# A change to a kernel

A Trainium2 kernel in raw Bass. Each change is traced through the code before it is run; then its result is given, and at the end why.

## The inputs

From the reference program:

~~~python
kernel_name = 'mk_gps_d2_gnn_r32_1842f0'
~~~

The reference program's inputs, by name, type and shape:

~~~text
x: float32 [625, 1024]
src: int32 [10625]
dst: int32 [10625]
edge_weight: float32 [10625]
L0_gnn_W: float32 [1024, 1024]
L0_mix_gamma1: float32 [1024]
L0_mix_beta1: float32 [1024]
L0_mix_wq: float32 [1024, 16, 64]
L0_mix_wk: float32 [1024, 16, 64]
L0_mix_wv: float32 [1024, 16, 64]
L0_mix_wo: float32 [16, 64, 1024]
L0_mix_w1: float32 [1024, 128]
L0_mix_b1: float32 [128]
L0_mix_w2: float32 [128, 1024]
L0_mix_b2: float32 [1024]
L0_ffn_gate_w: float32 [1024, 8]
L0_ffn_gate_up_w: float32 [8, 1024, 128]
L0_ffn_down_w: float32 [8, 64, 1024]
L1_gnn_rms_w: float32 [1024]
L1_gnn_W_down: float32 [1024, 256]
L1_gnn_Wl: float32 [256, 256]
L1_gnn_Wr: float32 [256, 256]
L1_gnn_att: float32 [4, 64]
L1_gnn_W_up: float32 [256, 1024]
L1_mix_Wq: float32 [1024, 1024]
L1_mix_Wk: float32 [1024, 1024]
L1_mix_Wv: float32 [1024, 1024]
L1_mix_Wo: float32 [1024, 1024]
L1_mix_bo: float32 [1024]
L1_mix_proj: float32 [266, 64]
L1_ffn_gate_w: float32 [16, 1024]
L1_ffn_We1: float32 [16, 511, 1024]
L1_ffn_be1: float32 [16, 511]
L1_ffn_We3: float32 [16, 511, 1024]
L1_ffn_be3: float32 [16, 511]
L1_ffn_We2: float32 [16, 1023, 512]
L1_ffn_be2: float32 [16, 1023]
L1_ffn_Ws1: float32 [1023, 1024]
L1_ffn_bs1: float32 [1023]
L1_ffn_Ws3: float32 [1023, 1024]
L1_ffn_bs3: float32 [1023]
L1_ffn_Ws2: float32 [1023, 1024]
L1_ffn_bs2: float32 [1023]
~~~

## The kernel

This version passes the check below. Parts that the changes do not touch are left out, as marked.

~~~python
from contextlib import ExitStack
import concourse.bass as bass
from concourse import mybir
F32 = mybir.dt.float32
BF16 = mybir.dt.bfloat16
F32R = mybir.dt.float32r
F16 = mybir.dt.float16
I32 = mybir.dt.int32
ACT = mybir.ActivationFunctionType
ALU = mybir.AluOpType
AX = mybir.AxisListType
P = 128
N = 625
T = 5
R = N // T
D = 1024
K = D // P
HALF = 512
HEADS, DH = 16, 64
EB = 85
# ... lines 21 to 23 left out
HID = GH * GD
NE0, FF0 = 8, 64
NE1, INTER = 16, 512
SLOTS_W = 6
BLK, SMALL = 128, 64
# ... lines 29 to 33 left out
class Steps:
    def __init__(self, sem):
        self.sem, self.n = sem, 0
    def mark(self, ins, by=1):
# ... lines 38 to 40 left out
class Router:
    def __init__(self, sb, scope, name, ne):
        self.p = sb(name + "_p", [R, T, ne], scope=scope)
        self.left = sb(name + "_left", [R, T, ne], scope=scope)
        self.key = sb(name + "_key", [R, T, ne], scope=scope)
        self.hot = sb(name + "_hot", [R, 2, T, ne], scope=scope)
        self.hit = sb(name + "_hit", [R, T, ne], scope=scope)
        self.w = sb(name + "_w", [R, T, ne], scope=scope)
        self.top = sb(name + "_top", [R, 2, T], scope=scope)
        self.sum = sb(name + "_sum", [R, T], scope=scope)
        self.pick = sb(name + "_pick", [R, T], scope=scope)
        self.rank = sb(name + "_rank", [R, ne], scope=scope)
class Ring:
    def __init__(self, banks, filled, emptied):
        self.banks, self.filled, self.emptied = banks, filled, emptied
        self.made = self.taken = 0
    def produce(self, pe):
        if self.made >= len(self.banks):
            pe.wait_ge(self.emptied, self.made - len(self.banks) + 1)
        self.made += 1
        return self.banks[(self.made - 1) % len(self.banks)]
    def consume(self, eng):
        self.taken += 1
        eng.wait_ge(self.filled, self.taken)
        return self.banks[(self.taken - 1) % len(self.banks)]
    def wait_empty(self, eng):
        if self.made:
            eng.wait_ge(self.emptied, self.made)
class Weights:
    def __init__(self, ring, loaded):
        self.ring, self.loaded = ring, loaded
        self.sources, self.slot_of, self.issued, self.taken, self.freed = [], [], 0, 0, []
    def loads(self, slot, n):
        return self.slot_of[:n].count(slot)
    def issue(self, sp, until=None):
        while self.issued < (len(self.sources) if until is None else until):
            n, src = self.issued, self.sources[self.issued]
            slot = self.slot_of[n]
            if self.loads(slot, n):
                last = max(m for m in range(n) if self.slot_of[m] == slot)
                if last >= len(self.freed):
                    break
                sp.wait_ge(*self.freed[last])
            sp.dma_start(self.ring[:, slot, 0:src.shape[1]], src).then_inc(self.loaded[slot], 16)
            self.issued += 1
    def free(self, sem, value):
        self.freed.append((sem, value))
    def take(self, pe):
        slot = self.slot_of[self.taken]
# ... lines 90 to 95 stand in the diff
    ctx = ExitStack()
    with ctx:
        def sem(name):
            return ctx.enter_context(nc.semaphore(name))
        def sb(name, shape, dt=F32, scope=ctx):
            return scope.enter_context(nc.sbuf_tensor(name, shape, dt))
# ... lines 102 to 115 left out
        wring = sb("wring", [P, SLOTS_W, 4096])
# ... lines 117 to 126 left out
        banks = [ctx.enter_context(nc.psum_tensor(f"bank{i}", [P, HALF], F32)) for i in range(8)]
        d_filled, d_emptied = sem("d_filled"), sem("d_emptied")
        s_filled, s_emptied = sem("s_filled"), sem("s_emptied")
        dring = Ring(banks[0:4], d_filled, d_emptied)
        sring = Ring(banks[4:8], s_filled, s_emptied)
        wt = Weights(wring, [sem(f"weights_in_{i}") for i in range(SLOTS_W)])
# ... lines 133 to 139 left out
        wt.sources = (
            [a["L0_W"][i] for i in range(2)] + [a["L0_wq"][i] for i in range(2)]
            + [a["L0_wk"][i] for i in range(2)] + [a["L0_wv"][i] for i in range(2)]
            + [a["L0_wo"][i] for i in range(2)] + [a["L0_mlp"]]
            + [a["L0_gate_up"][i] for i in range(2)] + [a["L0_down"]]
            + [a["L1_gnn_in"]]
# ... lines 146 to 151 left out
        wt.slot_of = ([0, 1, 2, 3, 0, 1, 2, 3, 2, 3, 0, 2, 3, 4, 5] + [n % 3 for n in range(MIX_LOADS, FFN_LOADS)]
                      + [3])
# ... lines 154 to 202 left out
        def pe_transposes(pe, src, chunks=K):
            for k in range(chunks):
# ... lines 205 to 208 left out
                ins.then_inc(ring.filled, 1)
            for g in range(chunks // 4):
# ... lines 211 to 215 left out
                ins.then_inc(ring.filled, 1)
# ... lines 217 to 230 left out
        def pe_turn(pe, src, t, ready):
            pe.wait_ge(normed.sem, ready)
            for g, ring in ((0, dring), (1, sring)):
# ... lines 234 to 236 left out
                ins.then_inc(ring.filled, 1)
# ... lines 238 to 245 left out
        def keep_turned_norm(eng, ring, parity, i, put):
            bank = ring.consume(eng)
            if i < 4:
                put(ln1_t[:, 2 * i + parity, 0:4 * R], bank[:, 0:4 * R], 2 * i + parity).then_inc(ring.emptied, 1)
# ... lines 250 to 270 left out
        def pe_wait_evacuated(pe):
            dring.wait_empty(pe)
            sring.wait_empty(pe)
        def pe_gemm_rows(pe, act_t, halves=2, chunks=K, beside=None, before=None):
            for h in range(halves):
                w = wt.take(pe)
                for t in range(T):
                    if before:
                        before(h * T + t)
                    bank = dring.produce(pe)
                    for k in range(chunks):
                        ins = pe.matmul(bank[0:R, :], act_t[:, k, tok(t)], w[:, k * HALF:(k + 1) * HALF],
                                        start=(k == 0), stop=(k == chunks - 1))
                    ins.then_inc(d_filled, 1)
                    if t == T - 1:
                        wt.free(dring.filled, dring.made)
                    if beside:
                        beside(h * T + t)
        def pe_gemm_cols(pe, act_t, halves=2, chunks=K, ring=dring, beside=None):
            for h in range(halves):
                w = wt.take(pe)
                for m in range(4):
                    for at, n in TOKEN_PIECES:
                        bank = ring.produce(pe)
                        for k in range(chunks):
                            ins = pe.matmul(bank[:, 0:n], w[:, k * HALF + m * P:k * HALF + (m + 1) * P],
                                            act_t[:, k, at:at + n], start=(k == 0), stop=(k == chunks - 1))
                        ins.then_inc(ring.filled, 1)
                    if beside:
                        beside(h, m)
                wt.free(ring.filled, ring.made)
        def pe_gemm_slot(pe, act_t, chunks):
            w = wt.take(pe)
            for h in range(2):
                for t in range(T):
                    bank = dring.produce(pe)
                    for k in range(chunks):
                        ins = pe.matmul(bank[0:R, :], act_t[:, k, tok(t)],
                                        w[:, k * D + h * HALF:k * D + (h + 1) * HALF],
# ... lines 310 to 315 stand in the diff
                    yield t, slice(h * HALF, (h + 1) * HALF), dring.consume(v)[0:R, :]
        def cols_tiles(eng, halves=2, ring=dring):
            for m in range(4 * halves):
                for at, n in TOKEN_PIECES:
                    yield m, slice(at, at + n), ring.consume(eng)[:, 0:n]
# ... lines 321 to 327 left out
        def as_turned(flat):
            return flat[:, 0:K * N].rearrange("p (k n) -> p k n", n=N)
        def as_rows(flat):
            return flat[0:R, 0:T * D].rearrange("r (t d) -> r t d", d=D)
        ln1_t = turned_a
        l0 = scope()
        CH_B = 5
        CHUNKS, CHUNK = EB // CH_B, CH_B * R
        eq_buf = sb("eq_buf", [P, CHUNK + D], scope=l0)
        eq, eq_part = eq_buf[0:R, 0:CHUNK], eq_buf[0:R, CHUNK:2 * CHUNK]
        bcast = eq_buf[0:R, CHUNK:CHUNK + D]
# ... lines 339 to 342 left out
        zeros = eq_buf[:, 0:HALF]
        upper = wring[:, 4:6, :].rearrange("p s c -> p (s c)")
        upper_at = [0]
        def above(floats, rows=R):
            upper_at[0] += floats
            return upper[0:rows, upper_at[0] - floats:upper_at[0]]
        support = above(T * D).rearrange("r (t d) -> r t d", d=D)
        rows_b = above(4 * CHUNK, P).rearrange("p (s k c) -> p s k c", s=2, k=2)
# ... lines 351 to 353 left out
        edge_sums = above(2 * EB).rearrange("r (b k) -> r b k", k=2)
        edge_at = above(EB).bitcast(I32)
        spare_row = above(1, P)
        spare_f = above(1)
# ... lines 358 to 364 stand in the diff
        tokens_in = [sem(f"tokens_in_{t}") for t in range(T)]
        x_in = tokens_in
        ints_in, ids_made, ids_out = sem("ints_in"), Steps(sem("ids_made")), sem("ids_out")
        tables_clear, rows_in = sem("tables_clear"), [sem("rows_in_0"), sem("rows_in_1")]
        chunk_made, dd = sem("chunk_made"), Steps(sem("dd"))
        added = [sem("added_0"), sem("added_1")]
        pairs_in = [sem("pairs_in_0"), sem("pairs_in_1")]
        pairs_summed, pairs_out, adj_turned = sem("pairs_summed"), sem("pairs_out"), sem("adj_turned")
# ... lines 373 to 378 stand in the diff
        vplus = flat_d[0:R, :].rearrange("r (t h d) -> r t h d", t=T, h=HEADS)
        l0.close()
        STAB = 0.001
# ... lines 382 to 387 stand in the diff
            @block.tensor
            def _(pe):
                pe.wait_ge(pool_step.sem, 1)
                pe_keep_busy(pe, 46)
# ... lines 392 to 399 left out
                def turn_norm(n):
                    if n == TURN_NORM_AT:
                        pe.wait_ge(normed.sem, 2 * T)
                    if TURN_NORM_AT <= n < TURN_NORM_AT + 5:
                        i = n - TURN_NORM_AT
                        for parity, ring in ((0, dring), (1, sring)):
                            bank = ring.produce(pe)
                            for j in range(4):
                                t, k = (j, 2 * i + parity) if i < 4 else (4, 4 * parity + j)
                                ins = pe.transpose(bank[:, tok(j)], ln1[:, t, k * P:(k + 1) * P], ident[0:R, 0:R])
                            ins.then_inc(ring.filled, 1)
                def beside(n):
                    turn_next(n)
                    turn_norm(n)
                pe_gemm_rows(pe, xn_t, before=wait_tile, beside=beside)
                pe.wait_ge(d_emptied, dring.made - 1)
# ... lines 416 to 425 stand in the diff
                    for t in range(T):
                        ins = pe.matmul(bank[:, 0:PAIR], kp[:, t, p * P:(p + 1) * P],
                                        vplus[:, t, 2 * p:2 * p + 2, :].rearrange("r h d -> r (h d)"),
                                        start=(t == 0), stop=(t == T - 1))
                    ins.then_inc(d_filled, 1)
                pe_wait_evacuated(pe)
                for t in range(T):
                    for p0, n in GROUPS:
                        bank = dring.produce(pe)
                        for p in range(p0, p0 + n):
                            ins = pe.matmul(bank[0:R, (p - p0) * PAIR:(p - p0 + 1) * PAIR], q_t[:, p, tok(t)],
                                            kvs[:, p, :], start=True, stop=True)
                        ins.then_inc(d_filled, 1)
                pe_wait_evacuated(pe)
                pe_transposes(pe, kp)
                pe_wait_evacuated(pe)
                def turn_adjacency(n):
# ... lines 443 to 446 left out
                    weights = pairs[:, t % 2, 0, :].rearrange("r (n k) -> r n k", k=2)[:, :, 0]
# ... lines 448 to 456 left out
            def _(pool):
# ... lines 458 to 468 left out
                for b in range(EB):
                    if b % CH_B == 0:
                        pool.wait_ge(chunk_made, b // CH_B + 1)
                    if b == 12 * CH_B:
                        pool.wait_ge(d_filled, marks["s1_read"][0] + 1)
                        pool.memset(vplus[:, :, :, DH:DH + 1], 1.0).then_inc(mix_set, 1)
                    if b == (CHUNKS - 1) * CH_B:
                        pool.memset(kvs, 0.0).then_inc(mix_set, 1)
# ... lines 477 to 481 left out
                def load_pairs(t):
                    for k in range(2):
                        pool.dma_start(pairs[:, t % 2, k, :],
                                       tables_d[k][0:N * N, :].rearrange("(d s) k -> d (s k)", s=N)[tok(t), :])\
                            .then_inc(pairs_in[t % 2], 16)
# ... lines 487 to 491 left out
                for t in range(T):
                    pool.wait_ge(pairs_in[t % 2], 32 * (t // 2 + 1))
# ... lines 494 to 496 left out
                    pool.dma_start(pairs_d[tok(t), :], pairs[:, t % 2, 0, :]).then_inc(pairs_out, 16)
# ... lines 498 to 501 left out
            def dve_ids(v):
                def step(ins):
                    ids_made.mark(ins)
                    after(v, ids_made)
                v.wait_ge(ints_in, 64)
# ... lines 507 to 519 left out
            def dve_chunk(v, c):
# ... lines 521 to 524 left out
                v.wait_ge(rows_in[c % 2], 32 * (c // 2 + 1))
# ... lines 526 to 545 left out
            def _(v):
                def copy(o, i):
                    return v.tensor_copy(o, i)
# ... lines 549 to 565 left out
                for n in range(2 * T):
                    t, cols = n % T, slice(n // T * HALF, (n // T + 1) * HALF)
                    v.tensor_copy(support[:, t, cols], dring.consume(v)[0:R, :]).then_inc(d_emptied, 1)
                    if n + 2 < T:
                        keep_turned_rows(v, dring, 0, xn_t, n + 2, copy)
# ... lines 571 to 587 left out
                        dve_chunk(v, n - 2)
                for n, (m, cols, bank) in enumerate(cols_tiles(v)):
                    v.tensor_scalar(q_t[:, m, cols], bank, 0.0, STAB, ALU.max, ALU.add).then_inc(d_emptied, 1)
                    if n == 0:
# ... lines 592 to 604 stand in the diff
                    v.tensor_copy(kvs[0:DH, p, 0:DH + 1], bank[0:DH, 0:DH + 1])
                    v.tensor_copy(kvs[DH:P, p, DH + 1:PAIR], bank[DH:P, DH + 1:PAIR]).then_inc(d_emptied, 1)
                for t in range(T):
                    for p0, n in GROUPS:
# ... lines 609 to 612 left out
                        v.tensor_tensor(kp[:, t, hs.start * DH:hs.stop * DH].rearrange("r (h d) -> r h d", d=DH),
                                        bank[:, :, 0:DH], den[:, hs].unsqueeze(2).to_broadcast([R, 2 * n, DH]),
                                        ALU.mult).then_inc(d_emptied, 1)
                evac_transposes(v, dring, 0, ln1_t, lambda o, i, k: v.tensor_copy(o, i))
                def keep_adjacency(n):
# ... lines 618 to 620 left out
                    v.tensor_copy(adj_t[:, 0:4, tok(t)], dring.consume(v)[0:R, 0:4 * R].rearrange("r (s n) -> r s n", n=R))\
                        .then_inc(d_emptied, 1)
                    v.tensor_copy(adj_t[:, 4, tok(t)], dring.consume(v)[0:R, 0:R]).then_inc(d_emptied, 1)
                dve_add_to_res(v, beside=keep_adjacency)
            @block.scalar
            def _(s):
                def load_rows(c):
                    for k, row in enumerate((pid_d, a["edge_w"])):
                        s.dma_start(rows_b[:, c % 2, k, :], row[:, c * CHUNK:(c + 1) * CHUNK].to_broadcast([P, CHUNK]))\
                            .then_inc(rows_in[c % 2], 16)
# ... lines 631 to 634 left out
                s.dma_start(ints[0:EB, 0:R], a["src_rows"]).then_inc(ints_in, 16)
                s.dma_start(ints[0:EB, P:P + R], a["dst_rows"]).then_inc(ints_in, 16)
                s.dma_start(ints[0:R, 2 * P:2 * P + EB], a["src"]).then_inc(ints_in, 16)
                s.dma_start(ints[0:R, 3 * P:3 * P + EB], a["dst"]).then_inc(ints_in, 16)
                def copy(o, i):
                    return s.activation(o, i, ACT.Copy)
                for t in range(T):
                    act_tile_root(s, t)
                    if t == 1:
                        for kept in range(2):
                            keep_turned_rows(s, sring, 1, xn_t, kept, copy)
                    if t == 2:
                        s.wait_ge(ids_made.sem, 4)
                        s.dma_start(pid_d.rearrange("o (b e) -> (o b) e", e=R), floats[0:EB, 0:R]).then_inc(ids_out, 16)
                for t in range(2, T):
                    keep_turned_rows(s, sring, 1, xn_t, t, copy)
                    if t == 2:
                        s.wait_ge(ids_out, 16)
                        load_rows(0)
                        load_rows(1)
                        act_ln_root(s)
                s.wait_ge(consts_in, 32)
                for i in range(5):
                    next_rows((2 + i,))
# ... lines 659 to 664 stand in the diff
                for t in range(T):
                    for r0, n in ((0, 112), (112, R - 112)):
                        sp.dma_start(support[r0:r0 + n, t, :], a["x"][t * R + r0:t * R + r0 + n, :]).then_inc(x_in[t], 16)
                    if t == 1:
                        wt.issue(sp, until=1)
# ... lines 670 to 675 left out
                wt.issue(sp, until=10)
                sp.wait_ge(pairs_out, 16 * T)
                sp.wait_ge(adj_turned, T)
                wt.issue(sp, until=13)
        mid_t = eq_buf[:, 0:N]
# ... lines 681 to 693 left out
        def spare(name, shape, scope=None):
# ... lines 695 to 698 left out
            flat = wring[0:shape[0], 5, spare_at[0] - size:spare_at[0]]
# ... lines 700 to 704 left out
        x_t, rows = turned_a, as_rows(flat_c)
# ... lines 706 to 726 left out
        def pe_turn_logits(pe, made, bank, flat):
            pe.wait_ge(d_emptied, made)
            for t in range(0, T, 2):
                rows = P if t < T - 1 else SMALL
# ... lines 731 to 733 left out
        def dve_keep_logits(v, flat):
            bank = dring.consume(v)
            for odd in range(2):
                rows, n = slice(odd * SMALL, (odd + 1) * SMALL), (T + 1 - odd) // 2 * R
                ins = v.tensor_copy(flat[rows, 0:n], bank[rows, 0:n])
            ins.then_inc(d_emptied, 1)
        def dve_top2(v, r, ne, call):
            def step(ins):
                dve_step.mark(ins)
                after(v, dve_step)
# ... lines 744 to 747 left out
            v.tensor_tensor(r.p[:], bank, per_row(r.top[:, 0, :]), ALU.subtract).then_inc(d_emptied, 1)
# ... lines 749 to 754 left out
            left = r.p
            for n in range(2):
# ... lines 757 to 761 left out
                if n == 0:
                    step(v.scalar_tensor_tensor(out=r.left[:], in0=r.hot[:, 0, :, :], scalar=-4.0, in1=r.p[:],
                                                op0=ALU.mult, op1=ALU.add))
                    left = r.left
# ... lines 766 to 789 left out
        def carve(floats, rows=R):
# ... lines 791 to 808 left out
        sums = context_flat[:, 0:N]
# ... lines 810 to 833 left out
        def logits_of(v, first):
# ... lines 835 to 841 left out
            v.tensor_reduce(
                logit[:, first:first + GB, :].rearrange("r b h -> r (b h)"),
                lrelu.rearrange("r b (h d) -> r (b h) d", d=GD), AX.X, ALU.add).then_inc(logits_made, 1)
# ... lines 845 to 882 left out
        counts = [flat[:, 0:2 * N].rearrange("r (n k) -> r n k", k=2) for flat in (lrelu_flat, wring[0:R, 2, 2048:])]
# ... lines 884 to 901 left out
        negs_made, ratio_set, features_set = sem("negs_made"), sem("ratio_set"), sem("features_set")
        CH = ((0, MC), (MC, MC), (2 * MC, M - 2 * MC))
        RATIO, EPS_F = float(M) ** -0.5, 1e-4
        UNITS, Q_LAG = HEADS * T, T
# ... lines 906 to 913 stand in the diff
        WEIGH_AT = {2: 0, 3: 1, 5: 2, 6: 3, 7: 4}
        UP_AT = {6: 0, 7: 1, 8: 2, 9: 3}
        def add_up(v, t):
            after(v, dve_step)
# ... lines 918 to 927 left out
        with nc.Block() as block:
            @block.tensor
            def _(pe):
                def agg_tile(n):
                    h, t = agg_order[n]
                    bank = dring.produce(pe)
                    for s in range(T):
                        ins = pe.matmul(bank[0:R, :], adj_t[:, s, tok(t)], support[:, s, h * HALF:(h + 1) * HALF],
# ... lines 936 to 941 left out
                pe_wait_evacuated(pe)
# ... lines 943 to 1029 left out
                def ends(h, m):
# ... lines 1031 to 1033 left out
                    for t in range(T):
                        bank = dring.produce(pe)
                        for side in range(2):
                            for k in range(2):
                                at = K * HID + side * 2 * HID + k * HID
# ... lines 1039 to 1101 left out
                pe_wait_evacuated(pe)
                for u in range(UNITS + Q_LAG + 3):
# ... lines 1104 to 1117 left out
                    if 0 <= k < UNITS:
# ... lines 1119 to 1122 left out
                        at = (t * HEADS + h) * (DH + 1)
                        for c, (m0, m) in enumerate(CH):
                            ins = pe.matmul(banks[4 + h % 2][0:m, c * WIDE:(c + 1) * WIDE], kf[:, k % 2, m0:m0 + m],
                                            v1_flat[:, at:at + WIDE], start=(t == 0 and c == 0), stop=(t == T - 1),
                                            skip_group_check=True)
                        ins.then_inc(hsem["k_used"], 1)
                    q = u - Q_LAG - 3
                    if 0 <= q < UNITS:
# ... lines 1131 to 1136 left out
                        at = t * (DH + 1)
                        for c, (m0, m) in enumerate(CH):
                            ins = pe.matmul(banks[6 + h % 2][0:R, at:at + 2 * (DH + 1)], qf_t[0:m, q % 2, c, :],
                                            context[0:m, h % 2, c, :], start=(c == 0), stop=(c == 2),
                                            skip_group_check=True)
# ... lines 1142 to 1156 left out
                pe_wait_evacuated(pe)
# ... lines 1158 to 1180 left out
                def up_product(t):
                    if t == 0:
                        up.append(wt.take(pe))
                    pe.wait_ge(s_emptied, gat_marks["rows", t])
# ... lines 1185 to 1202 left out
            def _(pool):
                pool_rank(pool, router, NE0, rank_made)
                pool.memset(no_edge[:], NO_EDGE).then_inc(fills_set, 1)
                for t in range(T):
                    pool.wait_ge(normed.sem, LN_MLP + t + 1)
                    pool.dma_start(res[:, t, :], a["x"][tok(t), :], accum_op=ALU.add).then_inc(x_added[t], 16)
# ... lines 1209 to 1228 left out
            def _(v):
# ... lines 1230 to 1238 left out
                def copy(o, i):
                    return v.tensor_copy(o, i)
# ... lines 1241 to 1252 left out
                for kind, n in tile_order:
# ... lines 1254 to 1261 left out
                    v.tensor_tensor(kp[:, n % T, half], bank, bcast[:, half], ALU.add).then_inc(d_emptied, 1)
# ... lines 1263 to 1324 left out
                for n, (at, cols) in enumerate(TOKEN_PIECES):
                    if n == 1:
                        keep_turned_rows(v, dring, 0, x1_t, T - 1, copy)
                    for m in range(2):
                        bank = dring.consume(v)
                        v.tensor_copy(down_t[:, m, at:at + cols], bank[:, 0:cols]).then_inc(d_emptied, 1)
# ... lines 1331 to 1361 left out
                def keep_sums(side):
                    v.wait_ge(squares_used, 4 * side + 4)
                    for n, (at, cols) in enumerate(TOKEN_PIECES):
                        v.tensor_copy(sums[:, at:at + cols], banks[SUMS_BANK[side] + n][:, 0:cols]).then_inc(sums_kept, 1)
# ... lines 1366 to 1374 left out
                for n in range(2 * T):
                    t, cols = n % T, slice(n // T * HALF, (n // T + 1) * HALF)
                    if n == 2 * T - 1:
                        bank = dring.consume(v)[0:R, 0:HEADS]
                        v.tensor_tensor(neg_k[:], neg_k[:], bank.unsqueeze(1).to_broadcast([R, T, HEADS]),
                                        ALU.subtract).then_inc(d_emptied, 1)
                        v.wait_ge(d_emptied, dring.taken)
                        v.sem_inc(negs_made, 1)
                    h0 = cols.start // DH
                    v.tensor_copy(v1[:, t, h0:h0 + HALF // DH, 0:DH],
                                  dring.consume(v)[0:R, :].rearrange("r (h d) -> r h d", d=DH)).then_inc(d_emptied, 1)
                    if n < KMAX_TILES:
                        for u in range(n * KMAX_U, (n + 1) * KMAX_U):
                            product = dring.consume(v)
                            h, t_key = kmax_unit(u)
                            v.tensor_reduce(kmax[:, t_key, h:h + 1], product[0:R, 0:M], AX.X, ALU.max)\
# ... lines 1391 to 1395 left out
                    if n == KMAX_TILES - 1:
                        keep_sums(1)
                        v.wait_ge(d_emptied, dring.taken)
                        v.tensor_reduce(hmax[:], kmax[:].rearrange("r t h -> r h t"), AX.X, ALU.max).then_inc(maxima_made, 1)
                    if n == KMAX_TILES:
                        bank = dring.consume(v)
                        dve_step.mark(v.tensor_reduce(gmax[:], bank[0:HEADS, 0:R], AX.X, ALU.max))
# ... lines 1403 to 1405 left out
                            .then_inc(maxima_made, 1)
                        keep_negs(neg_q)
                    if n in V_GROUP_AT:
                        for _ in edge_logits(v, V_GROUP_AT[n]):
# ... lines 1410 to 1416 stand in the diff
                        pair = top[:, t, h - 1:h + 1]
                        v.tensor_scalar(pair, pair, -1.0, None, ALU.mult).then_inc(tops_made, 1)
                def find_tops(t):
# ... lines 1420 to 1424 left out
                for u in range(UNITS + Q_LAG + 4):
                    q = u - Q_LAG
                    if 0 <= q < UNITS:
                        h, t = q // T, q % T
                        v.wait_ge(hsem["q_prod"], q + 1)
                        dve_step.mark(v.tensor_reduce(q_top[:, q % 2, 0:1], banks[1 + q % 2][0:R, 0:M], AX.X, ALU.max))
                        after(v, dve_step)
                        v.tensor_tensor(q_top[:, q % 2, 1:2], neg_q[:, t, h:h + 1], q_top[:, q % 2, 0:1],
                                        ALU.subtract).then_inc(hsem["q_top_made"], 1)
                    q = u - Q_LAG - 3
                    if 0 <= q < UNITS and q % T == T - 1:
                        h = q // T
                        v.wait_ge(hsem["q_used"], q + 1)
                        rows_o = banks[6 + h % 2][0:R, 0:T * (DH + 1)].rearrange("r (t d) -> r t d", d=DH + 1)
# ... lines 1439 to 1444 left out
                    if 0 <= k < UNITS and k % T == T - 1:
# ... lines 1446 to 1449 left out
                        for c, (m0, m) in enumerate(CH):
                            ins = v.tensor_copy(context[0:m, h % 2, c, 0:DH + 1],
                                                banks[4 + h % 2][0:m, c * WIDE:c * WIDE + DH + 1])
                        ins.then_inc(hsem["ctx_copied"], 1)
                    if u in LATE_STEP_AT:
                        next(late, None)
                for _ in late:
                    pass
# ... lines 1458 to 1464 stand in the diff
                    for h in range(GH):
                        if h % 2 == 0:
                            v.wait_ge(exps_made, 2 * t + h // 2 + 1)
                        soft.mark(v.tensor_tensor_reduce(probs[:, t % 2, h, :], probs[:, t % 2, h, :],
# ... lines 1469 to 1474 left out
                for n, (t, cols, bank) in enumerate(rows_tiles(v)):
# ... lines 1476 to 1491 left out
            def _(s):
# ... lines 1493 to 1501 left out
                def copy(o, i):
                    return s.activation(o, i, ACT.Copy)
# ... lines 1504 to 1519 left out
                def keep_hidden(t):
                    s.activation(x_t[:, 0:4, tok(t)], sring.consume(s)[:, 0:4 * R].rearrange("p (k r) -> p k r", k=4),
                                 ACT.Copy).then_inc(s_emptied, 1)
# ... lines 1523 to 1542 left out
                for buf in (q1_t, k1_t):
                    for m, cols, bank in cols_tiles(s, ring=sring):
                        s.activation(buf[:, m, cols], bank, ACT.Copy, scale=DN).then_inc(s_emptied, 1)
# ... lines 1546 to 1590 left out
                def keep_turned(t):
                    for a in range(T):
                        s.activation(probs_t[:, t % 2, a, :, :], sring.consume(s)[0:R, 0:GH * R]
                                     .rearrange("r (h d) -> r h d", h=GH), ACT.Copy).then_inc(s_emptied, 1)
                def keep_rows(t):
                    s.activation(gat_t[:, :, tok(t)], sring.consume(s)[:, 0:2 * R].rearrange("p (k r) -> p k r", k=2),
                                 ACT.Copy).then_inc(s_emptied, 1)
# ... lines 1598 to 1621 left out
            def _(sp):
# ... lines 1623 to 1636 left out
                for r0, n in ((0, 112), (112, R - 112)):
                    for table, at in ((xl_d, 0), (xr_d, HID)):
                        sp.dma_start(table.rearrange("(t p) d -> p t d", p=R)[r0:r0 + n],
                                     xlr[r0:r0 + n, :, at:at + HID]).then_inc(scratch_out, 16)
# ... lines 1641 to 1647 left out
                def load_split(to, rows, done):
                    for r0, n in ((0, 112), (112, R - 112)):
                        sp.dma_start(to[r0:r0 + n], rows[r0:r0 + n]).then_inc(done, 16)
# ... lines 1651 to 1693 left out
        def turn_big(pe, first=bank_ta, second=bank_tb):
            for bank, k0, filled in ((first, 0, ta_filled), (second, 4, tb_filled)):
# ... lines 1696 to 1698 left out
                ins.then_inc(filled, 1)
# ... lines 1700 to 1711 left out
        def gather(pool, to, index, done):
            pool.indirect_dma_start(out=to[:], out_offset=None, in_=xn3_d,
                                    in_offset=bass.IndirectOffsetOnAxis(ap=index, axis=0)).then_inc(done, 16)
# ... lines 1715 to 1720 left out
        earlier = sb("earlier", [P, P], scope=s12)
        before = sb("before", [R, T + 1, NE1], scope=s12)
# ... lines 1723 to 1745 left out
        def load_expert(sp, expert, m, slot):
            sp.dma_start(wring[:, slot, :], expert_rows[bass.ds(expert * 3 + m, 1), :, :]
                         .rearrange("m p c -> (m p) c")).then_inc(wt.loaded[slot], 16)
        with nc.Block() as block:
            @block.tensor
            def _(pe):
                def count_hits():
                    pe.wait_ge(hits_made, 1)
                    bank = dring.produce(pe)
                    flat = "r t e -> r (t e)"
# ... lines 1756 to 1788 left out
            def _(v):
                def step(ins):
                    dve_step.mark(ins)
                    after(v, dve_step)
                def per_row(x):
                    return x.unsqueeze(2).to_broadcast([R, T, NE1])
                def copy(o, i):
                    return v.tensor_copy(o, i)
# ... lines 1797 to 1904 left out
                v.tensor_reduce(upper_half[:], ident[:, SMALL:], AX.X, ALU.add).then_inc(places_made, 1)
# ... lines 1906 to 1912 left out
            def _(s):
                def copy(o, i):
                    return s.activation(o, i, ACT.Copy)
# ... lines 1916 to 2020 left out
        slots = wring[0:R].rearrange("p s c -> p (s c)")
# ... lines 2022 to 2025 left out
        mixed, summed = picks[:, 0], picks[:, 1]
# ... lines 2027 to 2031 left out
        S, TIMES, WT, DOT, E, ROOT, INV, A, Y0, C, TMP, HALVES, S3, T3, INNER, LAST = (
            slice(0, 2), slice(2, 4), slice(4, 6), 6, 7, 8, 9, 10, 11, slice(12, 14), 14, slice(15, 17), 17, 18, 19,
            20)
# ... lines 2035 to 2056 left out
        with nc.Block() as block:
# ... lines 2058 to 2076 left out
            def _(pe):
                pe_wait_evacuated(pe)
                def weights(slot, i):
                    pe.wait_ge(wt.loaded[slot], 16 * i + 16 * (SLOT_LOADS[slot] + 1))
# ... lines 2081 to 2122 left out
                def first_block():
                    pe.wait_ge(small_picked, 1)
                    small_product(weights(4, -1), 0)
                    small_product(weights(5, -1), 1).then_inc(gu_filled, 1)
# ... lines 2127 to 2137 left out
                def routed(i, first):
# ... lines 2139 to 2154 left out
                    small_product(weights(4, i), 1).then_inc(gu_filled, 1)
# ... lines 2156 to 2196 left out
            def _(v):
                def small_hidden(k):
                    v.wait_ge(biases_spread, 2 * k + 1)
                    v.wait_ge(gu_filled, k + 1)
                    for half in range(2):
                        rows = slice(half * SMALL, (half + 1) * SMALL)
# ... lines 2203 to 2214 left out
                def small_rows_out(k):
                    v.wait_ge(os_filled, k + 1)
                    for half in range(2):
                        rows = slice(half * SMALL, (half + 1) * SMALL)
                        at = 2 * INTER + half * HALF
# ... lines 2220 to 2261 left out
                def step(ins):
                    tail.mark(ins)
                    after(v, tail)
# ... lines 2265 to 2302 left out
                def finish(t, cols):
# ... lines 2304 to 2307 left out
                t1, t2 = (small[:, TIMES.start + n, :] for n in range(2))
# ... lines 2309 to 2347 left out
                whole, left, right = slice(0, D), slice(0, HALF), slice(HALF, D)
# ... lines 2349 to 2376 left out
                last = slice(4, 5)
# ... lines 2378 to 2385 left out
                v.scalar_tensor_tensor(out=res[:, 4, right], in0=tail_banks[5][0:R, :], scalar=small[:, INV, last],
                                       in1=res[:, 4, right], op0=ALU.mult, op1=ALU.add).then_inc(res_done, 1)
# ... lines 2388 to 2533 left out
            def _(sp):
# ... lines 2535 to 2561 left out
                sp.dma_start(wring[:, 0, :], a["L1_Ws2"][0]).then_inc(wt.loaded[0], 16)
                sp.wait_ge(u_filled, turns * 2)
                sp.dma_start(wring[:, 1, :], a["L1_Ws2"][1]).then_inc(wt.loaded[1], 16)
# ... lines 2565 to 2588 left out
def arrays_of(x, src, dst, edge_weight, **w):
# ... lines 2590 to 2626 left out
    slots = [e.reshape(NE1, -1, P, e.shape[2]).transpose(0, 2, 1, 3).reshape(NE1, P, 4096) for e in (e1, e3, e2)]
# ... lines 2628 to 2645 left out
~~~

## The check

Each version is built for the chip and then run in the instruction-level simulator with its race detector on. The run must end, and the outputs must be finite and agree with the reference within bounds. A version can fail by a data race, a semaphore race, a deadlock, NaN or inf, wrong values, a read of memory that it has not written, or a refusal by the build. The simulator fills memory that was never written with NaN and refuses most reads of bytes that still belong to an earlier tile. The race detector takes semaphore waits and drains, with what follows from them, as order. Queue order serves between TensorE's matmuls and transposes, except in the row-tile case below; on another engine it does not order a compute instruction's write after an earlier compute instruction's read, whatever the distance. It also counts as data races, when nothing orders them, two engines on one PSUM bank and 32-partition quadrant, reads included; two matmuls from different row tiles of one tiling mode into one bank and quadrant; and two Pool instructions in which different Q7 cores both read or both write the same 16 partitions, the cores being counted from each operand's start partition. A wait on an engine's compute instruction covers its earlier compute instructions. Most reads of SBUF or PSUM bytes last written under another tensor's name are refused, padding included.

## Change 1, to the kernel above

~~~diff
--- before.py
+++ after.py
@@ -90,6 +90,21 @@
         pe.wait_ge(self.loaded[slot], 16 * (self.loads(slot, self.taken) + 1))
         self.taken += 1
         return self.ring[:, slot, :]
+class Seven:
+    FILLS = ("last_left", "p1_0", "p1_1", "last_right", "p2_0", "p2_1", "p7_0", "p7_1", "p6_0", "p6_1",
+             "p4_0", "p4_1", "p5_0", "p5_1", "p3_0", "p3_1")
+    STEPS = ("s3", "s1_early", "s2", "t3", "t2", "t4", "s1", "u2_0", "u3_0", "u2_1", "u3_1", "t1", "s4",
+             "c21_0", "c21_1", "c22_0", "c22_1", "c12_0", "c12_1")
+    COPIES = ("c_left", "p1_0", "p1_1", "c_right", "c11_0", "c11_1")
+    def __init__(self, n, filled, stepped, copied):
+        self.filled, self.stepped, self.copied = filled, stepped, copied
+        self.fill_from, self.step_from, self.copy_from = (n * len(x) for x in (self.FILLS, self.STEPS, self.COPIES))
+    def copy(self, name):
+        return self.copy_from + self.COPIES.index(name) + 1
+    def fill(self, name):
+        return self.fill_from + self.FILLS.index(name) + 1
+    def step(self, name):
+        return self.step_from + self.STEPS.index(name) + 1
 def tok(t):
     return slice(t * R, (t + 1) * R)
 def gps_kernel(nc, a, out):
@@ -310,6 +325,94 @@
                                         start=(k == 0), stop=(k == chunks - 1))
                     ins.then_inc(d_filled, 1)
             wt.free(dring.filled, dring.made)
+        seven_sems = sem("seven_filled"), sem("seven_stepped"), sem("seven_copied")
+        X, W, Y, Z = (4, 5), (0, 1), (6, 7), (2, 3)
+        def pe_gemm_seven(pe, x, f, sums, free_banks):
+            left = wt.take(pe)
+            def tile(bank, at, weights, k0, done, start=True):
+                for k in range(4):
+                    ins = pe.matmul(banks[bank][0:R, :], at(k), weights[:, (k0 + k) * HALF:(k0 + k + 1) * HALF],
+                                    start=start and k == 0, stop=k == 3, skip_group_check=not start)
+                if done:
+                    ins.then_inc(f.filled, 1)
+            def rows(k0, t):
+                return lambda k: x[:, k0 + k, tok(t)]
+            def summed(n, p):
+                return lambda k: sums[n][:, k, tok(p)]
+            def until(name):
+                pe.wait_ge(f.stepped, f.step(name))
+            def last(bank, weights):
+                for k in range(K):
+                    ins = pe.matmul(banks[bank][0:R, :], x[:, k, tok(T - 1)], weights[:, k * HALF:(k + 1) * HALF],
+                                    start=(k == 0), stop=(k == K - 1))
+                ins.then_inc(f.filled, 1)
+            last(Y[1], left)
+            for p in range(2):
+                tile(X[p], rows(0, p), left, 0, True)
+            right = wt.take(pe)
+            last(Y[0], right)
+            free_banks()
+            for p in range(2):
+                pe.wait_ge(f.copied, f.copy(f"p1_{p}"))
+                tile(X[p], rows(4, p), left, 4, True, start=False)
+            until("t3")
+            for p in range(2):
+                tile(Z[p], summed(0, p), right, 0, True)
+            until("t2")
+            pe.wait_ge(f.copied, f.copy("c_right"))
+            for p in range(2):
+                tile(Y[p], summed(1, p), left, 0, True)
+            until("t4")
+            for p in range(2):
+                until(f"u3_{p}")
+                tile(Z[p], rows(4, 2 + p), left, 4, True, start=False)
+            until("t1")
+            for p in range(2):
+                tile(W[p], summed(0, p), left, 0, True)
+            wt.free(f.filled, f.fill("p5_1"))
+            until("s4")
+            for p in range(2):
+                until(f"c22_{p}")
+                tile(W[p], summed(1, p), right, 4, True, start=False)
+            wt.free(f.filled, f.fill("p3_1"))
+        def act_gemm_seven(s, f, place, shaped):
+            for name, fill, bank, t, h in (
+                    ("c_left", "last_left", Y[1], T - 1, 0), ("p1_0", "p1_0", X[0], 0, 1), ("p1_1", "p1_1", X[1], 1, 1),
+                    ("c_right", "last_right", Y[0], T - 1, 1), ("c11_0", "p2_0", X[0], 0, 0),
+                    ("c11_1", "p2_1", X[1], 1, 0)):
+                s.wait_ge(f.filled, f.fill(fill))
+                s.activation(place(t, h), shaped(banks[bank][0:R, :]), ACT.Copy).then_inc(f.copied, 1)
+        def dve_gemm_seven(v, x, f, sums, slots, place, shaped, finish=None):
+            a11, a12 = x[:, 0:4, 0:2 * R], x[:, 4:8, 0:2 * R]
+            a21, a22 = x[:, 0:4, 2 * R:4 * R], x[:, 4:8, 2 * R:4 * R]
+            b11, b21, b12, b22 = (wring[:, slot, k0 * HALF:(k0 + 4) * HALF] for slot in slots for k0 in (0, 4))
+            def step(name, out, in0, in1, op=ALU.add, fill=None, after_step=None):
+                if fill:
+                    v.wait_ge(f.filled, f.fill(fill))
+                if after_step:
+                    v.wait_ge(f.stepped, f.step(after_step))
+                v.tensor_tensor(out, in0, in1, op).then_inc(f.stepped, 1)
+            def bank(n):
+                return shaped(banks[n][0:R, :])
+            step("s3", sums[0], a11, a21, ALU.subtract)
+            step("s1_early", sums[1], a21, a22)
+            step("s2", sums[1], sums[1], a11, ALU.subtract, after_step="s1_early")
+            step("t3", b12, b22, b12, ALU.subtract, fill="last_right")
+            step("t2", b11, b12, b11, after_step="t3")
+            step("t4", b21, b21, b11, ALU.subtract, fill="p2_1", after_step="t2")
+            step("s1", sums[0], a21, a22, fill="p7_1")
+            for p in range(2):
+                v.wait_ge(f.copied, f.copy(f"p1_{p}"))
+                step(f"u2_{p}", place(p, 1), bank(Y[p]), place(p, 1), fill=f"p6_{p}")
+                step(f"u3_{p}", place(2 + p, 1), bank(Z[p]), place(p, 1), after_step=f"u2_{p}")
+            step("t1", b11, b22, b11, ALU.subtract, fill="p6_1", after_step="t4")
+            step("s4", sums[1], a12, sums[1], ALU.subtract, after_step="s2")
+            for p in range(2):
+                step(f"c21_{p}", place(2 + p, 0), bank(Z[p]), place(p, 1), fill=f"p4_{p}", after_step=f"u2_{p}")
+            for p in range(2):
+                step(f"c22_{p}", place(2 + p, 1), bank(W[p]), place(2 + p, 1), fill=f"p5_{p}", after_step=f"u3_{p}")
+            for p in range(2):
+                step(f"c12_{p}", place(p, 1), bank(W[p]), place(p, 1), fill=f"p3_{p}", after_step=f"u2_{p}")
         def rows_tiles(v, halves=2):
             for h in range(halves):
                 for t in range(T):
@@ -358,7 +461,11 @@
         seen = above(CH_B)
         sel = above(CH_B)
         assert upper_at[0] <= 2 * 4096
-        kvs = rows_b.rearrange("p s k c -> p (s k c)")[:, 0:K * 2 * (DH + 1)].rearrange("p (k d) -> p k d", k=K)
+        KVS = K * 2 * (DH + 1)
+        kvs = rows_b.rearrange("p s k c -> p (s k c)")[:, 0:KVS].rearrange("p (k d) -> p k d", k=K)
+        pair_sums = [flat.rearrange("p (k n) -> p k n", k=4) for flat in (
+            eq_buf[:, 0:4 * 2 * R], rows_b.rearrange("p s k c -> p (s k c)")[:, KVS:KVS + 4 * 2 * R])]
+        keys_seven, values_seven = (Seven(n, *seven_sems) for n in range(2))
         lower = wring[:, 0:2, :].rearrange("p s c -> p (s c)")
         pairs = lower[0:R, 0:8 * N].rearrange("r (s k c) -> r s k c", s=2, k=2)
         adj_t = lower[0:R, 8 * N:13 * N].rearrange("r (s n) -> r s n", n=N)
@@ -373,6 +480,7 @@
         mix_set, MIX_ONES, MIX_KVS = sem("mix_set"), 1, 2
         fills_set, FILL_ZEROS, FILL_NO_EDGE = sem("fills_set"), 1, 2
         spare_set = sem("spare_set")
+        keys_clipped = sem("keys_clipped")
         xn_t, ln1 = as_turned(flat_b), as_rows(flat_c)
         ints, floats = flat_d[:, 0:4 * P].bitcast(I32), flat_d[:, 4 * P:8 * P]
         q_t, kp = as_turned(flat_b), as_rows(flat_c)
@@ -382,6 +490,12 @@
         PAIR = 2 * (DH + 1)
         GROUPS = ((0, 3), (3, 3), (6, 2))
         marks = {}
+        def key_rows(t, h):
+            return kp[:, t, h * HALF:(h + 1) * HALF]
+        def value_rows(t, h):
+            return vplus[:, t, h * HALF // DH:(h + 1) * HALF // DH, 0:DH]
+        def by_head(rows):
+            return rows.rearrange("r (h d) -> r h d", d=DH)
         TURN_AT, EARLY_CHUNKS = 3, 8
         TURN_NORM_AT = 4
         with nc.Block() as block:
@@ -416,10 +530,13 @@
                 sring.wait_empty(pe)
                 marks["s1_read"] = (dring.made, sring.made)
                 pe_gemm_cols(pe, ln1_t)
-                pe_gemm_rows(pe, ln1_t)
+                pe_gemm_seven(pe, ln1_t, keys_seven, pair_sums, lambda: dring.wait_empty(pe))
                 marks["keys_done"] = wt.freed[5]
-                pe_gemm_rows(pe, ln1_t)
-                pe_wait_evacuated(pe)
+                pe_gemm_seven(pe, ln1_t, values_seven, pair_sums,
+                              lambda: pe.wait_ge(keys_seven.stepped, keys_seven.step("c12_1")))
+                pe.wait_ge(values_seven.stepped, values_seven.step("c12_1"))
+                pe.wait_ge(values_seven.copied, values_seven.copy("c11_1"))
+                pe.wait_ge(keys_clipped, T)
                 pe.wait_ge(mix_set, MIX_KVS)
                 for p in range(K):
                     bank = dring.produce(pe)
@@ -592,13 +709,12 @@
                         dve_chunk(v, EARLY_CHUNKS)
                     if n % 2:
                         dve_chunk(v, EARLY_CHUNKS + 1 + n // 2)
-                for t, cols, bank in rows_tiles(v):
-                    v.tensor_scalar(kp[:, t, cols], bank, 0.0, STAB, ALU.max, ALU.add).then_inc(d_emptied, 1)
-                v.wait_ge(mix_set, MIX_ONES)
-                for t, cols, bank in rows_tiles(v):
-                    h0 = cols.start // DH
-                    v.tensor_copy(vplus[:, t, h0:h0 + HALF // DH, 0:DH],
-                                  bank.rearrange("r (h d) -> r h d", d=DH)).then_inc(d_emptied, 1)
+                dve_gemm_seven(v, ln1_t, keys_seven, pair_sums, (0, 1), key_rows, lambda bank: bank)
+                v.wait_ge(keys_seven.copied, keys_seven.copy("c11_1"))
+                v.wait_ge(keys_seven.stepped, keys_seven.step("c12_1"))
+                for t in range(T):
+                    v.tensor_scalar(kp[:, t, :], kp[:, t, :], 0.0, STAB, ALU.max, ALU.add).then_inc(keys_clipped, 1)
+                dve_gemm_seven(v, ln1_t, values_seven, pair_sums, (2, 3), value_rows, by_head)
                 v.wait_ge(mix_set, MIX_KVS)
                 for p in range(K):
                     bank = dring.consume(v)
@@ -659,6 +775,9 @@
                     keep_turned_norm(s, sring, 1, i, lambda o, i, k: s.activation(
                         o, i, ACT.Identity, scale=gb[:, 0, k:k + 1], bias=gb[:, 1, k:k + 1]))
                 next_rows(range(7, CHUNKS))
+                act_gemm_seven(s, keys_seven, key_rows, lambda bank: bank)
+                s.wait_ge(mix_set, MIX_ONES)
+                act_gemm_seven(s, values_seven, value_rows, by_head)
                 evac_transposes(s, sring, 1, ln1_t, lambda o, i, k: s.activation(o, i, ACT.Copy))
             @block.sync
             def _(sp):
@@ -906,8 +1025,9 @@
         hs_names = ("k_prod", "k_exp", "k_feat", "k_used", "q_prod", "q_top_made", "q_exp", "q_turned",
                     "q_feat", "q_used", "ctx_copied", "o_copied")
         hsem = {n: sem(n) for n in hs_names}
-        score_in = [sem("score_in_0"), sem("score_in_1")]
-        count_in = [sem("count_in_0"), sem("count_in_1")]
+        score_in, count_in = rows_in, pairs_in
+        SCORES_FROM = [32 * len(range(n, CHUNKS, 2)) for n in range(2)]
+        COUNTS_FROM = [32 * len(range(n, T, 2)) for n in range(2)]
         TURN_AT = {4: 0, 5: 1, 6: 2, 7: 3, 8: 4}
         ROWS_AT = {5: 0, 6: 1, 7: 2, 8: 3, 9: 4}
         FIND_AT = {1: 0, 2: 1, 4: 2, 5: 3, 6: 4}
@@ -1410,7 +1530,7 @@
                             pass
                 def find_top(t, h):
                     if h == 0:
-                        v.wait_ge(score_in[t % 2], 32 * (t // 2 + 1))
+                        v.wait_ge(score_in[t % 2], SCORES_FROM[t % 2] + 32 * (t // 2 + 1))
                     soft.mark(v.tensor_reduce(top[:, t, h:h + 1], scores[:, t % 2, :, h], AX.X, ALU.max))
                     if h % 2:
                         after(v, soft)
@@ -1458,7 +1578,7 @@
                 v.wait_ge(hsem["o_copied"], HEADS)
                 evac_transposes(v, dring, 0, k1_t, lambda o, i, k: v.tensor_copy(o, i))
                 def weigh(t):
-                    v.wait_ge(count_in[t % 2], 32 * (t // 2 + 1))
+                    v.wait_ge(count_in[t % 2], COUNTS_FROM[t % 2] + 32 * (t // 2 + 1))
                     soft.mark(v.tensor_tensor(counts[t % 2][:, tok(t), 1], counts[t % 2][:, tok(t), 1],
                                               ident[0:R, 0:R], ALU.add))
                     after(v, soft)
~~~

### Trace

1. The hunks, in order.
- Class `Seven`: names 16 fills, 19 steps and 6 copies; call n starts at 16n, 19n and 6n.
- `pe_gemm_seven`, `act_gemm_seven`, `dve_gemm_seven`: three new semaphores; banks X=(4,5), W=(0,1), Y=(6,7), Z=(2,3); weight slots rewritten in place.
- `pair_sums`: `eq_buf[:, 0:1000]` and `rows_b` floats KVS to KVS+1000.
- `keys_clipped` semaphore; `key_rows`, `value_rows`, `by_head` views.
- PE: two `pe_gemm_rows` calls become two `pe_gemm_seven` calls plus closing waits.
- DVE: the key and value evacuations become two `dve_gemm_seven` calls and a clip. ACT: two `act_gemm_seven` calls.
- `score_in, count_in = rows_in, pairs_in`, with offsets added in two waits.

2. Do the emitted orders match the name tables? PE emits last_left, p1 x2, last_right, p2 x2, p7 x2, p6 x2, p4 x2, p5 x2, p3 x2: 16, in FILLS order. DVE emits s3, s1_early, s2, t3, t2, t4, s1, u2_0, u3_0, u2_1, u3_1, t1, s4, then c21, c22, c12 in pairs: 19, in STEPS order. ACT emits its six in COPIES order. The counts agree.

3. Is the algebra right? T3 = B22-B12 goes into b12. T2 = T3+B11 goes into b11. `step("t4", b21, b21, b11, ALU.subtract` holds B21-T2, which is -T4. T1 = B22-T2 = B12-B11. In Z, P7 gains A22·(-T4), so C21 = U2+P7-P4. W holds P5, read for C22 = U3+P5; then P3 = S4·B22 is added and C12 = U2+P5+P3. X holds P1, copied out, then P2 is added for C11. All four blocks are right. Tile 4 takes the plain eight-chunk product into banks 7 and 6.

4. Do the `start=False` products accumulate? P2 in X, P4 in Z and P3 in W each follow a `start=True` product in the same bank, with no other matmul there between. The Trainium skill's PSUM page says that a matmul without `first_mm` adds where the bit is set, and engine reads do not alter bits. This closes.

5. Are the rewrites of weights and sums ordered? t3 waits last_right, behind which last_left and p1 are also complete. t4 waits p2_1, the last original B21 reader, and step t2. t1 waits p6_1, the last T2 reader, and t4. s1 overwrites `sums[0]` after p7_1. s4 follows the p6_1 wait already taken for t1, and s2. `wt.free` at p5_1 and p3_1 follows the last read of each slot; indices 4 to 7 use slots 0,1,2,3, matching `(0, 1)` and `(2, 3)`.

6. Does `pair_sums[1]` meet kvs or leave its buffer? KVS = 8·2·65 = 1040. The end is 2040, and `rows_b` has 4·625 = 2500 floats. Pool's memset covers 0 to 1039 only, so the two are disjoint. Chunk 16 runs at n = 15, before s3. Whether its last reads of eq and `rows_b` are waited for before s3 and s1_early write depends on `dve_chunk` lines that are left out; no finding rests there. Loads of `bcast`, which overlaps `eq_buf` from 625, are also left out.

7. Are input and destination accesses ordered? The odd chunks of `ln1_t` come from ACT through `put(...).then_inc(ring.emptied, 1)`. PE takes `sring.wait_empty(pe)` before the query product, whose d_filled DVE has waited on, so DVE's new reads are covered. ACT takes MIX_ONES before writing vplus. Shapes are [125,512] for keys and [125,8,64] for values. Each new DVE instruction has at most one PSUM input. The clip waits on keys' c11_1 and c12_1, covering both writers of kp.

8. Bank reuse within keys, values first set aside. Banks 4 to 7 are free after `sring.wait_empty(pe)`, and Z and W follow `dring.wait_empty`. p2_p waits copy p1_p. p6 into banks 6 and 7 waits c_right, which is after c_left. p4 into Z waits u3_p, and p3 into W waits c22_p. These close.

9. Bank reuse from keys into values, bank by bank.
- Bank 7: values `last(Y[1], left)` comes after the keys' `until(f"u3_{p}")` with p = 1, which covers u2_1. Closed.
- Bank 6: likewise by u3_0.
- Banks 2, 3, 0, 1: `free_banks()` waits keys' c12_1. Closed.
- Banks 4 and 5: the last keys readers are ACT's c11_0 and c11_1, copies 5 and 6. Values writes them with `tile(X[p], rows(0, p), left, 0, True)`, before `free_banks()`. Which wait covers the ACT reads?

10. Follow the chain. PE's copied waits in keys are p1_0 = 2, p1_1 = 3 and c_right = 4. None asks for 5 or 6. Could a DVE step carry it? Inside keys, DVE waits copied only at 2 and 3. Its wait for copy 6 stands after the call, before the clip. PE's step waits end at keys' c22_1 before values p1, and even the later c12_1 precedes DVE's wait for 6. The first values step that PE waits for is t3, after p1.

11. Could the weight load supply the order? `wt.take(pe)` waits for load 6 into slot 2, whose reuse wait is `freed[2]`, the query product's d_filled mark, which precedes c11. ACT's c11 copies increment only `f.copied`, and the readers of that semaphore are all printed. ACT's later values copy waits for last_left but gives nothing that PE awaits before p1.

12. So PE may write bank 4 for values p1_0 while ACT's `("c11_0", "p2_0", X[0], 0, 0)` still reads it; bank 5 is the same with c11_1. Both cover partitions 0 to 124. ACT probably finishes long before, since p7 through p3 run between, but elapsed time is no order. The skill's PSUM page asks that PSUM be semaphore-guarded by bank and quadrant.

13. Remaining places. The final PE waits name values' c12_1, values' c11_1 and `keys_clipped` = 5, so later ring products are guarded. Chunks per parity are 9 and 8, giving offsets 288 and 256; pair loads are 3 and 2, giving 96 and 64. Both match 32 per load pair. Four semaphores are added and four removed.

14. Ranking: the missing order between keys' c11 reads and values' p1 writes in banks 4 and 5 is present on every schedule, and nothing printed deadlocks or gives wrong values earlier. The left-out chunk reads could at most add another race of the same kind. The forecast is a data race between TensorE and ScalarE on those banks.

Verdict before the run: it fails with a data race (chance of passing: 6 in 100).

### Result

The version failed with a data race.

~~~text
PsumBankConflict: PSUM bank conflict (core 0): PE WRITE(bank4) and the earlier Activation READ(bank4) both use PSUM bank 4, partitions 0-31, and nothing orders them: the earlier instruction is Activation instruction #63 and engine PE is only synchronized with Activation instructions through #62.
Prior Instruction I-2145 : ACT Activation wait:S[seven_filled]>=5 out=[dt.float32@flat_c_set:[[5120, 125], [1, 512]]] in=[dt.float32@bank4_set:[[512, 125], [1, 512]], 0, 1, 0] func=ActivationFunctionType.Copy  update:S[seven_copied]++1
Current Instruction I-544 :  PE Matmult out=[dt.float32@bank4_set:[[512, 125], [1, 512]]] in=[dt.float32@wring_set+8192:[[24576, 128], [1, 512]], dt.float32@region_a_set:[[5120, 128], [1, 125]]] start_tensor_calc=True stop_tensor_calc=False tile_size=(128, 128) tile_position=(0, 0) 
~~~

## Trying a fix

Step 12 found it through steps 9 to 11. Activation #63 is the keys' `c11_0`, waiting `seven_filled` 5 (`p2_0`) and reading bank4; the values' first `p1_0` matmul writes it. PE holds Activation only through #62, `c_right`, copy 4. Bank 5 needs copy 6 likewise.

~~~diff
--- before.py
+++ after.py
@@ -533,4 +533,5 @@
                 pe_gemm_seven(pe, ln1_t, keys_seven, pair_sums, lambda: dring.wait_empty(pe))
                 marks["keys_done"] = wt.freed[5]
+                pe.wait_ge(keys_seven.copied, keys_seven.copy("c11_1"))
                 pe_gemm_seven(pe, ln1_t, values_seven, pair_sums,
                               lambda: pe.wait_ge(keys_seven.stepped, keys_seven.step("c12_1")))
~~~

Waiting for copy 6 also covers copy 5, so both reads of banks 4 and 5 precede every values product. Both copies need only fills 5 and 6, which PE has already issued, so no cycle arises; values' increments follow in ACT order, so the count is safe. The other banks close as step 9 says. The remaining risk is a hidden race in the values' half, or with left-out loads into `eq_buf` or the weight slots, which now overlap different work. Chance of passing: 77 in 100.

The patched version stopped with an error in the simulator.

~~~text
RuntimeError: Attempt to update semaphore #137 pairs_in_0 but it's being used by a software dma
~~~

### A second try, on top of the first

The first fault is gone: this run no longer reports the bank conflict and shows a fault that it hid. Semaphore #137, `pairs_in_0`, is already used by a software DMA: `load_pairs` issues `pool.dma_start(...)` with `.then_inc(pairs_in[t % 2], 16)`. The change's line `score_in, count_in = rows_in, pairs_in` lets the later count loads update it too, likely through `load_split` on `sp`, which is a hardware queue. `COUNTS_FROM` corrects the value but cannot change that use; `pairs_in_1` has the same fault. `rows_in` is raised by `s.dma_start`, so the score half stays. A repair can take two finished semaphores raised only from hardware queues. `ints_in` takes four printed loads, 64, awaited by DVE; `ids_out` takes one, 16, awaited by ACT. Reusing them preserves the change's saving, where two fresh semaphores would undo it.

~~~diff
--- before.py
+++ after.py
@@ -1027,7 +1027,7 @@
                     "q_feat", "q_used", "ctx_copied", "o_copied")
         hsem = {n: sem(n) for n in hs_names}
-        score_in, count_in = rows_in, pairs_in
+        score_in, count_in = rows_in, (ints_in, ids_out)
         SCORES_FROM = [32 * len(range(n, CHUNKS, 2)) for n in range(2)]
-        COUNTS_FROM = [32 * len(range(n, T, 2)) for n in range(2)]
+        COUNTS_FROM = [64, 16]
         TURN_AT = {4: 0, 5: 1, 6: 2, 7: 3, 8: 4}
         ROWS_AT = {5: 0, 6: 1, 7: 2, 8: 3, 9: 4}
~~~

The count loads no longer touch a semaphore that Pool's software DMAs raise, and their waits start from 64 and 16, the totals of the printed earlier loads. Both totals are awaited in the first block, so no old increment can fill a new count. A left-out increment of `ints_in` or `ids_out` would spoil an offset, and a left-out count load issued from Pool would clash again. Races in the rewritten weight slots or the later block may also still be hidden. Chance of passing: 76 in 100.

The patched version passed the check.

The passing run confirms the patched version as a whole; it was not run on a chip. The patch cures both faults and keeps the seven-product scheme. The first wait stands before `last(Y[1], left)`, slightly earlier than the X tiles need, so that bank 7 product is also ordered after the copies, which it does not need. The second try guessed `load_split` and the absence of left-out increments of `ints_in` and `ids_out`; the pass supports its offsets.

## Why change 1 failed

The check's rule decides the first fault: two engines on one PSUM bank and quadrant need an order, reads included. The Trainium skill's PSUM page likewise says to guard by bank × quadrant with semaphores. Before the change, both key and value products used the `dring` banks, where `produce` waits for `d_emptied` before a bank is reused, and ScalarE evacuated none of them.

The second fault has another rule: the simulator refuses an update by another kind of updater of a semaphore that a software DMA is using, whatever count the waits start from. The separate `count_in_0` and `count_in_1` kept the count loads away from the semaphores of Pool's pair loads. The message does not name the refused update and the count loads are left out, so that they are the updater, from a hardware queue, is inferred; the pass after moving them agrees with it.

On a chip the outcome of the first fault is unclear. A late copy would collide or read values data, but the p7 to p3 products and several DVE waits lie between (not run). What the shared semaphore would do there was not run either.

The trace in hindsight. Steps 9 to 12 decided the first fault and hold; bank 5 was not reported, but the wait on copy 6 covers it too. Step 13's 96 and 64 recount correctly from the printed pair loads, yet correct totals did not settle the reuse of `pairs_in`: the trace did not ask which kind of DMA raises it. Step 14 foresaw at most another race of the same kind, while the second stop was a refusal over a semaphore. Step 6 left the `dve_chunk` and `bcast` lines open; the patched version keeps those buffers and passes, so the check raises no objection there.

To carry over. When a routine with fixed PSUM banks is called twice in a row, list the last reader of each bank in the first call and find a TensorE wait that covers it before that bank's first write in the second call. A wait placed later does not cover it, and a wait on another engine's semaphore covers it only if that engine's own waits, with what follows from them, covered the reader before it raised the awaited value. When a semaphore is reused, check not only its earlier total but also who raised it: the simulator can refuse to let another kind of updater take over one that software DMAs use.
